# A change to a kernel

A Trainium2 kernel in raw Bass. Each change is traced through the code before it is run; then its result is given, and at the end why.

## The inputs

From the reference program:

~~~python
kernel_name = 'mk_seq_postln_d1_jaxref_r8_6379e1'
_drawn_inputs = setup_inputs
def setup_inputs(seed: int=0):
    np.random.seed(seed)
    _w = jnp.asarray
    def _L0_attn_setup():
        import jax, jax.numpy as jnp
        import numpy as np
        B, S, D_MODEL = (4, 256, 128)
        NUM_HEADS, HEAD_DIM = (16, 64)
        EPS = 1e-06
        key = jax.random.key(seed)
        ks = jax.random.split(key, 6)
        hd = NUM_HEADS * HEAD_DIM
        scale_in = 1.0 / np.sqrt(D_MODEL)
        scale_hd = 1.0 / np.sqrt(hd)
        return {'x': jax.random.normal(ks[0], (B, S, D_MODEL), dtype=jnp.float32), 'w_q': jax.random.normal(ks[1], (D_MODEL, hd), dtype=jnp.float32) * scale_in, 'w_k': jax.random.normal(ks[2], (D_MODEL, hd), dtype=jnp.float32) * scale_in, 'w_v': jax.random.normal(ks[3], (D_MODEL, hd), dtype=jnp.float32) * scale_in, 'w_proj': jax.random.normal(ks[4], (hd, D_MODEL), dtype=jnp.float32) * scale_hd, 'b_proj': jax.random.normal(ks[5], (D_MODEL,), dtype=jnp.float32) * 0.01, 'ln_gamma': jnp.ones((D_MODEL,), dtype=jnp.float32), 'ln_beta': jnp.zeros((D_MODEL,), dtype=jnp.float32)}
    _L0_attn_in = _L0_attn_setup()
    def _L0_ffn_setup():
        import jax, jax.numpy as jnp
        import numpy as np
        DIM = 128
        HIDDEN = 384
        SCALE = 1.0 / 127.0
        def _dequant(w_int, dtype):
            return w_int.astype(dtype) * jnp.asarray(SCALE, dtype)
        key = jax.random.key(seed)
        k_x, k_g, k_u, k_d = jax.random.split(key, 4)
        x = jax.random.normal(k_x, (4, 256, DIM), dtype=jnp.float32)
        w_gate = jax.random.randint(k_g, (HIDDEN, DIM), -127, 128, dtype=jnp.int32)
        w_up = jax.random.randint(k_u, (HIDDEN, DIM), -127, 128, dtype=jnp.int32)
        w_down = jax.random.randint(k_d, (DIM, HIDDEN), -127, 128, dtype=jnp.int32)
        return {'x': x, 'w_gate': w_gate, 'w_up': w_up, 'w_down': w_down}
    _L0_ffn_in = _L0_ffn_setup()
    _d = {'L0_attn_x': _L0_attn_in['x'], 'L0_attn_w_q': _L0_attn_in['w_q'], 'L0_attn_w_k': _L0_attn_in['w_k'], 'L0_attn_w_v': _L0_attn_in['w_v'], 'L0_attn_w_proj': _L0_attn_in['w_proj'], 'L0_attn_b_proj': _L0_attn_in['b_proj'], 'L0_attn_ln_gamma': _L0_attn_in['ln_gamma'], 'L0_attn_ln_beta': _L0_attn_in['ln_beta'], 'L0_ffn_w_gate': _L0_ffn_in['w_gate'], 'L0_ffn_w_up': _L0_ffn_in['w_up'], 'L0_ffn_w_down': _L0_ffn_in['w_down']}
    _x0 = _d['L0_attn_x']
    _d['L0_attn_x'] = jax.random.normal(jax.random.fold_in(jax.random.key(seed), 1), (4, 1024, 128), dtype=_x0.dtype)
    del _x0
    return _d
def setup_inputs(seed=0):
    import zlib
    import numpy as np
    out = dict(_drawn_inputs(seed))
    spreads = {'L0_attn_ln_gamma': (1.0, 0.2), 'L0_attn_ln_beta': (0.0, 0.1)}
    factors = {'L0_attn_b_proj': 6.191}
    for name, (base, spread) in spreads.items():
        noise = np.random.default_rng([zlib.crc32(name.encode()), seed]).standard_normal(out[name].shape)
        drawn = base * np.exp(spread * noise) if base else spread * noise
        out[name] = jnp.asarray(drawn.astype(out[name].dtype))
    for name, factor in factors.items():
        out[name] = (out[name] * factor).astype(out[name].dtype)
    return out
~~~

## The kernel

This version passes the check below. Parts that the changes do not touch are left out, as marked.

~~~python
from contextlib import ExitStack
import concourse.bass as bass
from concourse import mybir
F32 = mybir.dt.float32
F16 = mybir.dt.float16
I32 = mybir.dt.int32
ALU = mybir.AluOpType
ACT = mybir.ActivationFunctionType
AX_X = mybir.AxisListType.X
ROWS = (slice(0, 64), slice(64, 128))
SUM_ROWS = ((slice(0, 32), slice(32, 64)), (slice(64, 96), slice(96, 128)))
def attention_ffn_program(nc, x, w_q, w_k, w_v, w_proj, b_proj, ln_gamma, ln_beta, w_gate, w_up, w_down, out):
    B, S, D = x.shape
    HD = w_q.shape[1]
    HIDDEN = w_gate.shape[0]
    DH = 64
    T = B * S
    TILES = T // 128
    KT = S // 128
    PB = HD // 128
    PAIRS = B * PB
    HB = HIDDEN // 128
    GROUP = 512
    GT = GROUP // 128
    GROUPS = T // GROUP
    STEPS = 2 * KT
    RING = KT
    ADDS = KT - 1
    W_SCALE = 64.0
    Q_SCALE = DH ** -0.5 / W_SCALE
    MAXJ = 2 * KT
    HALF = KT
    assert D == 128 and S == 1024 and DH * 2 == 128 and PB == 8
    with ExitStack() as ctx:
        def sb(name, shape, dt):
            return ctx.enter_context(nc.sbuf_tensor(name, shape, dt))
        def sem(name):
            return ctx.enter_context(nc.semaphore(name))
# ... lines 39 to 59 left out
        inv_dram = nc.dram_tensor("inv_dram", [2, S], F32)
# ... lines 61 to 68 left out
        beta_all = sb("beta_all", [128, D], F32)
        wg_split = sb("wg_split", [128, 2, HB, 128], F16)
        wu_split = sb("wu_split", [128, 2, HB, 128], F16)
        wd_t = sb("wd_t", [128, HB, 128], F32)
        stage = probs[:, :, :, :].rearrange("p r h n -> p (r h n)")
        w_stage = [stage[:, k * HD:(k + 1) * HD] for k in range(3)]
# ... lines 75 to 79 left out
        h_all = w_split[:, :, :, :].rearrange("p j k n -> p (j k n)").bitcast(F32)
        h_buf = [h_all[:, s * HB * GROUP:(s + 1) * HB * GROUP] for s in range(2)]
        x1_hi = [a[0][:, 0:GROUP] for a in (k_hi, m_tile)]
        x1_lo = [a[0][:, GROUP:2 * GROUP] for a in (k_hi, m_tile)]
# ... lines 84 to 91 left out
        EPS = (1e-6, 1e-5, 1e-5)
        eps_tile = [sb(f"eps_tile{k}", [128, 2, GT], F32) for k in range(3)]
        ps = ctx.enter_context(nc.psum_tensor("ps", [128, 4096], F32))
        bank = [ps[:, k * 512:(k + 1) * 512] for k in range(8)]
# ... lines 96 to 105 left out
        down_last = ps[:, 0:GT * 512].rearrange("p (t n) -> p t n", n=512)[:, :, 0:D]
        gate_ps = bank[0:2 * HB:2]
        up_ps = bank[1:2 * HB:2]
        down_ps, turn_ps = bank[6:8]
        x_loaded = [sem(f"x_loaded{b}") for b in range(B)]
# ... lines 111 to 183 left out
        silu_done = sem("silu_done")
        h_ready = sem("h_ready")
        downed = sem("downed")
        r2_ready = sem("r2_ready")
# ... lines 188 to 190 left out
        LAST = PAIRS - 1
        VISITS = {7: range(0, 8), 15: range(8, 16)}
        SPREAD_AT = 7
        TURN_BEFORE = {3: 1, 11: 0}
        RING_USERS = ["K", "Q", "V", "S0", "S1", "S2", "S3", "S4", "S5", "S6", "S7", "SPREAD", "S8", "S9", "S10", "S11",
                      "S12", "S13", "S14", "S15"]
        def ring_of(user):
            return ring_ps[RING_USERS.index(user) % 2]
        def ring_before(user, absent):
            at = RING_USERS.index(user) - 2
            while at >= 0 and RING_USERS[at] in absent:
                at -= 2
            return RING_USERS[at] if at >= 0 else None
        def couple_of(m):
            return couple_ps[(m + m // HALF) % 2]
        SHARED = 3
        BASE_FROM = B
        PREPARE_FROM = PB + 1
        PREPARED = B - 1
        def prepare_step(p):
            at = p.number - PREPARE_FROM
            if 0 <= at < PREPARED * PB:
                return at // PB, at % PB
            return None, None
        def normed_once(g, k):
            return GROUPS // 2 + g % 2 if k and g > GROUPS - 3 else g // 2 + 1
        def adds_to(step):
            return step // KT * ADDS + max(step % KT, 1)
        block = ctx.enter_context(nc.Block())
        class Pair:
            def __init__(self, eng, i, off):
                self.eng, self.i, self.off, self.kept = eng, i, off, {}
            def times(self, n, more=0):
                if isinstance(self.i, int):
                    return (2 * self.i + self.off) * n + more
                if n not in self.kept:
                    self.kept[n] = self.eng.snap(self.i * (2 * n))
                return self.kept[n] + (self.off * n + more)
            def second(self, n, more=0):
                if isinstance(self.i, int):
                    return (2 * self.i + self.off) // 2 * n + more
                key = ("half", n)
                if key not in self.kept:
                    self.kept[key] = self.eng.snap(self.i * n)
                return self.kept[key] + (self.off // 2 * n + more)
            def batch(self, n, more=0):
                if isinstance(self.i, int):
                    return (2 * self.i + self.off) // PB * n + more
                return self.eng.snap((self.i + self.off // 2) // (PB // 2) * n + more)
            def step(self, by):
                other = Pair(self.eng, self.i, self.off + by)
                other.kept = self.kept
                return other
            def batch_cols(self):
                if isinstance(self.i, int):
                    b = (2 * self.i + self.off) // PB
                    return slice(b * S, (b + 1) * S)
                return bass.ds(self.eng.snap((self.i + self.off // 2) // (PB // 2) * S), S)
            def cols(self):
                if isinstance(self.i, int):
                    g = 2 * self.i + self.off
                    return slice(g * GROUP, (g + 1) * GROUP)
                return bass.ds(self.times(GROUP), GROUP)
            @property
            def number(self):
                return 2 * self.i + self.off if isinstance(self.i, int) else None
            @property
            def begin(self):
                return isinstance(self.i, int) and 2 * self.i + self.off < 1
            @property
            def early(self):
                return isinstance(self.i, int) and 2 * self.i + self.off < 2
            @property
            def parity(self):
                return self.off % 2
        def over_pairs(eng, pair, last_pair):
            for number in range(LAST):
                pair(Pair(eng, 0, number), min(number, 2), False)
            last_pair(Pair(eng, 0, LAST))
        def split_tiles(a):
            return a.rearrange("p (t d) -> p t d", d=D)
# ... lines 272 to 277 left out
            def load_x(b):
                sp.dma_start(x_tok[:, b * S:(b + 1) * S].rearrange("p (t d) -> p t d", d=D), x_t[b])\
                  .then_inc(x_loaded[b], 16)
# ... lines 281 to 293 left out
            def fetch_wp(m):
                if m >= 2:
                    sp.wait_ge(projected, m - 1)
                sp.dma_start(wp_slot[m % 2][:, :], w_proj[m % PB * 128:(m % PB + 1) * 128, :])\
                  .then_inc(wp_here[m % 2], 16)
            def fetch_sums(q):
                sp.wait_ge(sum_kept, q + 1)
                if q:
                    sp.wait_ge(inverted, q)
                for c in range(2):
                    for h in range(2):
                        row = SUM_ROWS[c][h].start
                        sp.dma_start(sum_t[ROWS[c], h, :], row_sum[row:row + 1, :].rearrange("a (p t) -> a p t", p=64))\
                          .then_inc(sum_t_here, 16)
            def spread_inverse(q):
                sp.wait_ge(inverted, q + 1)
                if q:
                    sp.wait_ge(inv_here, 32 * q)
                sp.dma_start(inv_dram.rearrange("h (p t) -> p h t", p=128), inv_t[:, :, :]).then_inc(inv_in_dram, 16)
                sp.wait_ge(inv_in_dram, 16 * (q + 1))
                if q:
                    sp.wait_ge(o_normed, q)
                for h in range(2):
                    sp.dma_start(row_inv[ROWS[h], :], inv_dram[h:h + 1, :].to_broadcast([64, S]))\
                      .then_inc(inv_here, 16)
            def place_max(n, c):
                sp.wait_ge(m_rows, 2 * n + c + 1)
                if n < 2:
                    sp.wait_ge(padded, 3)
                else:
                    sp.wait_ge(scores, STEPS * (n - 1))
                for h in range(2):
                    sp.dma_start(m_tile[n % 2][64 * h:64 * h + 1, c * GROUP:(c + 1) * GROUP]
                                 .rearrange("a (t n) -> a t n", n=128),
                                 max_rows[c][KT // 2 * h:KT // 2 * (h + 1), :]).then_inc(m_here[n % 2], 16)
# ... lines 329 to 411 left out
            def add_x(g):
                cols = slice(g * GROUP, (g + 1) * GROUP)
                tiles = split_tiles(y_tok[:, cols])
                pool.wait_ge(t_ready, g + 1)
                pool.tensor_tensor(tiles, tiles, gamma_all[:, :].unsqueeze(1).to_broadcast([128, GT, D]), ALU.mult)\
                    .then_inc(gamma_done, 1)
                pool.wait_ge(gamma_done, g + 1)
                pool.wait_ge(x_based, B - 1)
                pool.tensor_tensor(y_tok[:, cols], y_tok[:, cols], x_tok[:, cols], ALU.add).then_inc(r1_ready, 1)
            def groups():
                for g in range(GROUPS + 1):
                    if g == 3:
                        add_x(GROUPS - 2)
                    if g in (4, 5):
                        rstd_of(GROUPS - 6 + g, 1, 1)
                    if g == 4:
                        add_x(GROUPS - 1)
                    if g >= 1:
                        rstd_of(g - 1, 1, 2)
                    if g == 2:
                        rstd_of(GROUPS - 2, 2, 0)
# ... lines 433 to 436 left out
        def _(act):
            for k, w in enumerate((w_q, w_k)):
                act.dma_start(w0_stage[:, k, :], w[:, 0:128]).then_inc(w0_loaded, 16)
            def split_w(at, k):
                act.wait_ge(qkv_loaded[k], 16)
                act.activation(w_stage[k], w_stage[k], ACT.Copy, scale=W_SCALE).then_inc(w_scaled, 1)
                act.wait_ge(w_scaled, at + 1)
                act.activation(w_split[:, 1:, 2 * k, :], w_stage[k].rearrange("p (j n) -> p j n", n=128)[:, 1:, :],
                               ACT.Copy).then_inc(w_high, 1)
            def split_x(b):
                act.wait_ge(x_turned, b + 1)
                act.activation(x_split[:, b, 0, :], x_ps[b], ACT.Copy).then_inc(x_high, 1)
            def keep_q(n, src):
                act.wait_ge(q_proj, n.times(1, 1))
                act.activation(q_hi[n.parity][:, :], src, ACT.Copy, scale=Q_SCALE).then_inc(q_high, 1)
            def keep_k(n, src, first=False):
                act.wait_ge(k_proj, n.times(1, 1))
                if not first:
                    act.wait_ge(scores, n.times(STEPS, -STEPS))
                act.activation(k_hi[n.parity][:, :], src, ACT.Copy, scale=1 / W_SCALE).then_inc(k_high, 1)
            def keep_v(n, src, first=False):
                act.wait_ge(v_proj, n.times(1, 1))
                if not first:
                    act.wait_ge(weighed, n.times(STEPS, -STEPS))
                act.activation(v_slot[n.parity][:, :, :], src.rearrange("p (t n) -> p t n", n=128), ACT.Copy,
                               scale=1 / W_SCALE).then_inc(v_kept, 1)
            def keep_max_rows(n, c):
                act.wait_ge(m_turned, 2 * n.number + c + 1)
                if n.number:
                    before = n.number - 1
                    act.wait_ge(m_here[before % 2], before // 2 * 64 + 32 * (c + 1))
                act.activation(max_rows[c][:, :], turned_ps[c][0:KT, 0:128], ACT.Copy).then_inc(m_rows, 1)
# ... lines 469 to 481 left out
            def keep_o(q, c, first):
                act.wait_ge(weighed, q.times(STEPS, (c + 1) * KT))
                if not first and c == 0:
                    act.wait_ge(o_normed, q.times(1, -1))
                act.activation(o_raw[q.parity][:, c * GROUP:(c + 1) * GROUP], o_ps[c], ACT.Copy).then_inc(o_kept, 1)
            def split_sum(q, c, last=False):
                act.wait_ge(summed, q.times(2 * ADDS, (c + 1) * ADDS))
                if last:
                    act.wait_ge(summed_late, (c + 1) * ADDS)
                if not q.begin:
                    act.wait_ge(sum_spread, q.times(1))
                act.activation(sum_split[:, 0, c, :, :], prob_sum[q.parity][:, c, :, :], ACT.Copy).then_inc(sum_high, 1)
            def keep_sum(q, src, first):
                act.wait_ge(sum_spread, q.times(1, 1))
                if not first:
                    act.wait_ge(sum_t_here, q.times(64))
                act.activation(row_sum[:, :], src[:, 0:GROUP], ACT.Copy).then_inc(sum_kept, 1)
# ... lines 499 to 521 left out
            def keep_ffn():
                for k, w_t in enumerate((wg_split[:, 0, :, :], wu_split[:, 0, :, :], wd_t[:, :, :])):
                    act.wait_ge(ffn_turned, k + 1)
                    act.activation(w_t, ffn_ps[k].rearrange("p (j n) -> p j n", n=128), ACT.Copy,
                                   scale=1.0 if k == 2 else W_SCALE).then_inc(ffn_kept, 1)
# ... lines 527 to 585 left out
            def turn_kept(g):
                act.wait_ge(x1_turned, g + 1)
                act.activation(x1_hi[g % 2], turn_ps, ACT.Copy).then_inc(x1_high, 1)
            def silu(g, j):
                act.wait_ge(gated, g * HB + j + 1)
                if g:
                    act.wait_ge(h_ready, (g - 1) * HB + j + 1)
                act.activation(sil[j], gate_ps[j], ACT.Silu, scale=1 / W_SCALE).then_inc(silu_done, 1)
            def groups():
# ... lines 595 to 613 left out
        def _(pe):
            pe.wait_ge(made, 4)
            def turn_x(b):
                pe.wait_ge(x_loaded[b], 16)
                for t in range(KT):
                    cols = slice((b * KT + t) * D, (b * KT + t + 1) * D)
                    mm = pe.transpose(x_ps[b][:, t * 128:(t + 1) * 128], x_tok[:, cols], ident[:, :])
                mm.then_inc(x_turned, 1)
            def turn_ffn(k):
                for j in range(HB):
                    mm = pe.transpose(ffn_ps[k][:, j * 128:(j + 1) * 128], ffn_f[k][:, j * 128:(j + 1) * 128],
                                      ident[:, :])
                mm.then_inc(ffn_turned, 1)
            def project(w, x_hl, k, dst, done):
                for t in range(3):
                    project_pass(w, x_hl, k, dst, t, done)
            def project_pass(w, x_hl, k, dst, t, done):
                wp, xp = ((2 * k, 1), (2 * k + 1, 0), (2 * k, 0))[t]
                for c in range(2):
                    mm = pe.matmul(dst[:, c * 512:(c + 1) * 512], w[:, wp, :], x_hl[:, xp, c * 512:(c + 1) * 512],
                                   start=t == 0, stop=t == 2)
                if t == 2:
                    mm.then_inc(done, 1)
            def project_values(w, x_hl, dst):
                for t in range(KT):
                    for i, (wp, xp) in enumerate(((4, 1), (5, 0), (4, 0))):
                        mm = pe.matmul(dst[:, t * 128:(t + 1) * 128], x_hl[:, xp, t * 128:(t + 1) * 128],
                                       w[:, wp, :], start=i == 0, stop=i == 2)
                mm.then_inc(v_proj, 1)
# ... lines 643 to 690 left out
                                   k_hi[n.parity][ROWS[h], half * 512:(half + 1) * 512], start=True, stop=True)
                mm.then_inc(max_scores, 1)
            def turn_max(n, c):
                pe.wait_ge(m_joined, n.times(2, c + 1))
                pe.matmul(turned_ps[c][0:64, 0:128], max16[:, :], neg_ident[:, :], start=True, stop=True)\
                  .then_inc(m_turned, 1)
            def score(p, step, absent):
                s, c, kt = p.parity, step // KT, step % KT
                dst = ring_of(f"S{step}")
                keys, queries = slice(kt * 128, (kt + 1) * 128), slice(c * 512, (c + 1) * 512)
                ring_free(p, f"S{step}", absent)
                if step == 0:
                    pe.wait_ge(q_low, p.times(1, 1))
                    pe.wait_ge(k_low, p.times(1, 1))
                for t, (k, q) in enumerate(((k_hi, q_hi), (k_lo, q_hi), (k_hi, q_lo))):
                    for h in range(2):
                        pe.matmul(dst[:, h * 512:(h + 1) * 512], k[s][ROWS[h], keys], q[s][ROWS[h], queries],
                                  start=t == 0, stop=False)
                if kt == 0:
                    pe.wait_ge(m_here[s], p.second(64, 32 * (c + 1)))
                for h in range(2):
                    mm = pe.matmul(dst[:, h * 512:(h + 1) * 512], ones[ROWS[h], :], m_tile[s][ROWS[h], queries],
                                   start=False, stop=True)
                mm.then_inc(scores, 1)
            def weigh(p, step, first, last):
                c, kt = step // KT, step % KT
                pe.wait_ge(exped, p.times(STEPS, step + 1))
                if kt == 0 and c == 0:
                    pe.wait_ge(v_kept, p.times(1, 1))
                if kt == 0 and c == 0:
                    pe.wait_ge(row_max, p.times(MAXJ, MAXJ - 1))
                if kt == 0 and c == 1:
                    pe.wait_ge(row_max, p.times(MAXJ, MAXJ if last else MAXJ + HALF - 1))
                for h in range(2):
                    mm = pe.matmul(o_ps[c][ROWS[h], :], v_slot[p.parity][:, kt, ROWS[h]], probs[:, kt, h, :],
                                   start=kt == 0, stop=kt == KT - 1)
                mm.then_inc(weighed, 1)
            def spread_sum(q, dst):
                pe.wait_ge(sum_high, q.times(2, 2))
                pe.wait_ge(sum_low, q.times(2, 2))
                for part in (1, 0):
                    for c in range(2):
                        for h in range(2):
                            mm = pe.matmul(dst[SUM_ROWS[c][h], 0:GROUP], ones[:, 0:32], sum_split[:, part, c, h, :],
                                           start=part == 1, stop=part == 0)
                mm.then_inc(sum_spread, 1)
            def project_o(q, dst):
                pe.wait_ge(o_normed, q.times(1, 1))
                pe.wait_ge(wp_here[q.parity], q.second(16, 16))
                for t in range(KT):
                    mm = pe.matmul(dst[:, t * D:(t + 1) * D], o_norm[:, t * 128:(t + 1) * 128],
                                   wp_slot[q.parity][:, :], start=True, stop=True)
                mm.then_inc(projected, 1)
            start = Pair(pe, 0, 0)
            pe.wait_ge(x_loaded[0], 16)
            for t in range(KT):
                mm = pe.transpose(x_ps[0][:, t * 128:(t + 1) * 128], x_tok[:, t * D:(t + 1) * D], ident[:, :])
                if t == KT // 2 - 1:
                    mm.then_inc(x0_turned, 1)
            mm.then_inc(x_turned, 1)
            w0, x0 = w_split[:, 0, :, :], x_split[:, 0, :, :]
            def first_project(k, dst, c, done):
                half = slice(c * 512, (c + 1) * 512)
                for t, (wp, xp) in enumerate(((2 * k, 0), (2 * k + 1, 0), (2 * k, 1))):
                    if t == 0:
                        pe.wait_ge(w0_high, 1)
                        pe.wait_ge(x0_high, c + 1)
                    if t == 1:
                        pe.wait_ge(w0_low, 1)
                    if t == 2 or k == 1:
                        pe.wait_ge(x0_low, c + 1)
                    mm = pe.matmul(dst[:, half], w0[:, wp, :], x0[:, xp, half], start=t == 0, stop=t == 2)
                mm.then_inc(done, 1)
            def first_couple(m):
                qt, half = m % (HALF // 2), m // (HALF // 2)
                if m >= 2:
                    pe.wait_ge(row_max, m - 1)
                for h in range(2):
                    mm = pe.matmul(couple_of(m)[:, h * 512:(h + 1) * 512], q_hi[0][ROWS[h], qt * 128:(qt + 1) * 128],
                                   k_hi[0][ROWS[h], half * 512:(half + 1) * 512], start=True, stop=True)
                mm.then_inc(max_scores, 1)
            first_project(0, head_q, 0, head_half)
            first_project(1, head_k, 0, head_half)
            first_project(1, head_k, 1, k_proj)
            w1 = w_split[:, 1, :, :]
            for m in range(HALF):
                if m == 0:
                    pe.wait_ge(head_kept, 2)
                if m == HALF // 2:
                    pe.wait_ge(k_high, 1)
                first_couple(m)
                if m == 1:
                    first_project(0, head_q, 1, q_proj)
                if m == 4:
                    pe.wait_ge(w_high, 1)
                    pe.wait_ge(w_low, 1)
                    pe.wait_ge(k_low, 1)
                if 4 <= m <= 6:
                    project_pass(w1, x0, 1, ring_of("K"), m - 4, k_proj)
                if m == 6:
                    pe.wait_ge(w_high, 2)
                    pe.wait_ge(w_low, 2)
                    pe.wait_ge(q_low, 1)
                    project_pass(w1, x0, 0, ring_of("Q"), 0, q_proj)
            project_pass(w1, x0, 0, ring_of("Q"), 1, q_proj)
            turn_max(start, 0)
            project_pass(w1, x0, 0, ring_of("Q"), 2, q_proj)
            pe.wait_ge(row_max, HALF)
            pe.wait_ge(w0_low, 2)
            project_values(w0, x0, head_v)
            pe.wait_ge(ffn_cast, 3)
            turn_ffn(0)
            pe.wait_ge(m_rows, 1)
            turn_ffn(1)
            pe.wait_ge(v_kept, 1)
            turn_ffn(2)
            pe.wait_ge(w_low, 3)
            pe.wait_ge(padded, 3)
            pe.wait_ge(consts, 1)
            def pair(p, behind, last):
                n, q, r = p.step(1), p.step(-1), p.step(-2)
                absent = ("K", "Q", "V") if last else () if behind else ("V",)
                if not last:
                    w_n, x_n = w_split[:, n.number % PB, :, :], x_split[:, n.number // PB, :, :]
                if not last and behind:
                    if n.number >= PB:
                        pe.wait_ge(x_high, n.number // PB)
                        pe.wait_ge(x_low, n.number // PB)
                    ring_free(p, "K", absent)
                    project(w_n, x_n, 1, ring_of("K"), k_proj)
                    ring_free(p, "Q", absent)
                    project(w_n, x_n, 0, ring_of("Q"), q_proj)
                if last:
                    turn(0)
                if behind == 2:
                    pe.wait_ge(o_kept, p.times(2))
                    pe.wait_ge(m_rows, p.times(2, 1))
                    project_o(r, late)
                if not last and behind:
                    ring_free(p, "V", absent)
                    project_values(w_n, x_n, ring_of("V"))
                for step in range(STEPS):
                    if step < KT:
                        max_tiles(p, HALF + step)
                    elif not last:
                        max_tiles(n, step - KT)
                    score(p, step, absent)
                    for old in VISITS.get(step, ()):
                        if old in TURN_BEFORE and not (last and old >= KT):
                            turn_max((p, n)[old // KT], TURN_BEFORE[old])
                            if old < KT and 1 <= p.number < B:
                                turn_x(p.number)
                        weigh(p, old, behind == 0, last)
                    if step == SPREAD_AT and last:
                        turn(1)
                    if step == SPREAD_AT and not behind:
                        pe.wait_ge(w_high, 3)
                        pe.wait_ge(w_low, 3)
                        ring_free(p, "SPREAD", absent)
                        project_values(w_n, x_n, ring_of("SPREAD"))
                    if step == SPREAD_AT and behind:
                        ring_free(p, "SPREAD", absent)
                        spread_sum(q, ring_of("SPREAD"))
            end = Pair(pe, 0, LAST)
            def turn(g):
                pe.wait_ge(x1_ready, g + 1)
                if g:
                    pe.wait_ge(x1_low, g)
                else:
                    pe.wait_ge(m_rows, 2 * PAIRS - 1)
                if g == 1:
                    pe.wait_ge(m_rows, 2 * PAIRS)
                for t in range(GT):
                    tile = (g * GT + t) * D
                    mm = pe.transpose(turn_ps[:, t * 128:(t + 1) * 128], y_tok[:, tile:tile + D], ident[:, :])
                mm.then_inc(x1_turned, 1)
            def gate_up(g, j):
                if j == 0:
                    pe.wait_ge(x1_high, g + 1)
                    pe.wait_ge(x1_low, g + 1)
                if g:
                    pe.wait_ge(h_ready, (g - 1) * HB + j + 1)
                for w_t, dst in ((wg_split, gate_ps), (wu_split, up_ps)):
                    if g == 0 and j == 2 and dst is up_ps:
                        pe.wait_ge(sum_kept, PAIRS)
                    for t, (wp, x1) in enumerate(((0, x1_hi), (1, x1_hi), (0, x1_lo))):
                        mm = pe.matmul(dst[j], w_t[:, wp, j, :], x1[g % 2], start=t == 0, stop=t == 2)
                mm.then_inc(gated, 1)
            def down(g):
                pe.wait_ge(h_ready, (g + 1) * HB)
                if g:
                    pe.wait_ge(r2_ready, g)
                for t in range(GT):
                    for j in range(HB):
                        mm = pe.matmul(down_ps[:, t * D:(t + 1) * D],
                                       h_buf[g % 2][:, j * GROUP + t * 128:j * GROUP + (t + 1) * 128],
                                       wd_t[:, j, :], start=j == 0, stop=j == HB - 1)
                mm.then_inc(downed, 1)
            def last_down(g):
                for j in range(HB):
                    pe.wait_ge(h_ready, g * HB + max(j, 1) + 1)
                    for t in range(GT):
                        mm = pe.matmul(bank[t][:, 0:D], h_buf[g % 2][:, j * GROUP + t * 128:j * GROUP + (t + 1) * 128],
                                       wd_t[:, j, :], start=j == 0, stop=j == HB - 1)
                        if j == HB - 1 and t % 2:
                            mm.then_inc(downed, 1)
            def groups():
                gate_up(0, 0)
                gate_up(0, 1)
                project_o(end.step(-1), beside)
                spread_sum(end, last_spread)
                pe.wait_ge(o_kept, 2 * PAIRS)
                gate_up(0, 2)
                for g in range(1, GROUPS):
                    gate_up(g, 0)
                    if g == 1:
                        pe.wait_ge(y_added, LAST)
                    if g + 1 < GROUPS:
                        turn(g + 1)
                    down(g - 1)
                    if g == 2:
                        project_o(end, late)
                    gate_up(g, 1)
                    if g == 2:
                        pe.wait_ge(y_added, PAIRS)
                    gate_up(g, 2)
                last_down(GROUPS - 1)
            over_pairs(pe, pair, lambda p: pair(p, 2, True))
            groups()
        @block.vector
        def _(dve):
            for s in range(2):
                dve.memset(m_tile[s][:, :], 0.0).then_inc(padded, 1)
            dve.memset(max16[:, :], 0.0).then_inc(padded, 1)
            def split_x(b):
                dve.wait_ge(x_high, b)
                dve.tensor_tensor(x_split[:, b, 1, :], x_ps[b], x_split[:, b, 0, :], ALU.subtract).then_inc(x_low, 1)
            def part_q(n, src):
                dve.wait_ge(q_high, n.times(1, 1))
                dve.scalar_tensor_tensor(out=q_lo[n.parity][:, :], in0=src, scalar=Q_SCALE, in1=q_hi[n.parity][:, :],
                                         op0=ALU.mult, op1=ALU.subtract).then_inc(q_low, 1)
            def part_k(n, src):
                dve.wait_ge(k_high, n.times(1, 1))
                dve.scalar_tensor_tensor(out=k_lo[n.parity][:, :], in0=src, scalar=1 / W_SCALE,
                                         in1=k_hi[n.parity][:, :], op0=ALU.mult, op1=ALU.subtract).then_inc(k_low, 1)
            def first_max(m):
                dve.wait_ge(max_scores, m + 1)
                dve.tensor_reduce(tile_max[0][:, m % (HALF // 2)::KT // 2, m // (HALF // 2)],
                                  couple_of(m).rearrange("p (h n) -> p h n", h=2), AX_X, ALU.max).then_inc(row_max, 1)
            def max_tiles(n, m):
                at = m % HALF
                dve.wait_ge(max_scores, n.times(MAXJ, m + 1))
                dve.tensor_reduce(tile_max[m // HALF][:, at // 2::KT // 2, at % 2],
                                  couple_of(m).rearrange("p (h n) -> p h n", h=2), AX_X, ALU.max).then_inc(row_max, 1)
            def join_max(n, c, first=False):
                dve.wait_ge(row_max, n.times(MAXJ, HALF * (c + 1)))
                if first:
                    dve.wait_ge(padded, 3)
                else:
                    dve.wait_ge(m_turned, n.times(2, c))
                dve.tensor_reduce(max16[:, 0:KT], tile_max[c][:, :, :], AX_X, ALU.max).then_inc(m_joined, 1)
            def invert(q, first=False):
                dve.wait_ge(sum_t_here, q.times(64, 64))
                if not first:
                    dve.wait_ge(inv_in_dram, q.times(16))
                dve.reciprocal(inv_t[:, :, :], sum_t[:, :, :]).then_inc(inverted, 1)
            def split_sum(q, c):
                dve.wait_ge(sum_high, q.times(2, c + 1))
                dve.tensor_tensor(sum_split[:, 1, c, :, :], prob_sum[q.parity][:, c, :, :], sum_split[:, 0, c, :, :],
                                  ALU.subtract).then_inc(sum_low, 1)
            def norm_o(r, first=False):
                dve.wait_ge(inv_here, r.times(32, 32))
                dve.wait_ge(o_kept, r.times(2, 2))
                if not first:
                    dve.wait_ge(projected, r.times(1))
                dve.tensor_tensor(o_norm[:, :], o_raw[r.parity][:, :], row_inv[:, :], ALU.mult).then_inc(o_normed, 1)
            def add_y(q, src):
                dve.wait_ge(projected, q.times(1, 1))
                y = y_tok[:, q.batch_cols()]
                dve.tensor_tensor(y, src, y, ALU.add).then_inc(y_added, 1)
            start = Pair(dve, 0, 0)
            dve.wait_ge(w0_high, 1)
            dve.scalar_tensor_tensor(out=w_split[:, 0, 1:5:2, :], in0=w0_stage[:, 0:2, :], scalar=W_SCALE,
                                     in1=w_split[:, 0, 0:4:2, :], op0=ALU.mult, op1=ALU.subtract).then_inc(w0_low, 1)
            for c in range(2):
                half = slice(c * GROUP, (c + 1) * GROUP)
                dve.wait_ge(x0_high, c + 1)
                dve.tensor_tensor(x_split[:, 0, 1, half], x_ps[0][:, half], x_split[:, 0, 0, half], ALU.subtract)\
                   .then_inc(x0_low, 1)
            dve.wait_ge(w0_high, 2)
            dve.scalar_tensor_tensor(out=w_split[:, 0, 5, :], in0=w0_stage[:, 2, :], scalar=W_SCALE,
                                     in1=w_split[:, 0, 4, :], op0=ALU.mult, op1=ALU.subtract).then_inc(w0_low, 1)
            for m in range(HALF):
                first_max(m)
                if m == 3:
                    part_k(start, head_k)
                if m == 5:
                    part_q(start, head_q)
            join_max(start, 0, True)
            def ffn_lows():
                for k, w_t in enumerate((wg_split, wu_split)):
                    dve.wait_ge(ffn_kept, k + 1)
                    dve.scalar_tensor_tensor(out=w_t[:, 1, :, :], in0=ffn_ps[k].rearrange("p (j n) -> p j n", n=128),
                                             scalar=W_SCALE, in1=w_t[:, 0, :, :], op0=ALU.mult, op1=ALU.subtract)\
                       .then_inc(ffn_low, 1)
            def base_x(b):
                tiles = split_tiles(x_tok[:, b * S:(b + 1) * S])
                dve.tensor_tensor(tiles, tiles, beta_all[:, :].unsqueeze(1).to_broadcast([128, KT, D]), ALU.add)\
                   .then_inc(x_based, 1)
            def pair(p, behind, last):
                n, q, r = p.step(1), p.step(-1), p.step(-2)
                batch, prepared = prepare_step(p)
                part_k(n, ring_of("K"))
                part_q(n, ring_of("Q"))
                if not behind:
                    ffn_lows()
                if p.number == 2:
                    dve.wait_ge(y_begun, B + 1)
                if behind == 2:
                    add_y(r, late)
                for m in range(MAXJ):
                    max_tiles(p if m < HALF else n, (m + HALF) % MAXJ)
                    if m == 7:
                        join_max(p, 1)
                    if m == 7 and behind:
                        split_sum(q, 1)
                    if m == 7 and 1 <= p.number < B:
                        split_x(p.number)
                    if m == 7 and BASE_FROM <= p.number < BASE_FROM + B - 1:
                        base_x(p.number - BASE_FROM + 1)
                    if m == 7 and prepared == 0:
                        stats_of(2 * batch, 0)
                        stats_of(2 * batch + 1, 0)
                    if m == 7 and prepared == 2:
                        scale_gamma(batch)
                    if m == 7 and prepared == 3:
                        add_x(batch)
                    if m == 7 and prepared == 4:
                        stats_of(2 * batch, 1)
                        stats_of(2 * batch + 1, 1)
                    if m == 11 and behind:
                        invert(q, behind == 1)
                join_max(n, 0)
                split_sum(p, 0)
                if behind:
                    norm_o(q, behind == 1)
            def last_pair(p):
                q, r = p.step(-1), p.step(-2)
                turn_low(0)
                add_y(r, late)
                for m in range(HALF, MAXJ):
                    max_tiles(p, m)
                join_max(p, 1)
                split_sum(q, 1)
                dve.sem_inc(summed_late, SHARED)
                for c in range(2):
                    tot = prob_sum[p.parity][:, c, 1:2, :]
                    for kt in range(1, KT):
                        done = c * ADDS + kt
                        if done <= SHARED:
                            continue
                        if done == SHARED + 1:
                            dve.wait_ge(summed, p.times(2 * ADDS, SHARED))
                        dve.wait_ge(exped, p.times(STEPS, c * KT + kt + 1))
                        if kt == 1:
                            dve.wait_ge(sum_low, p.times(2, -2))
                            a = probs[:, 0, 1:2, :]
                        else:
                            dve.wait_ge(summed_late, done - 1)
                            a = tot
                        dve.tensor_tensor(tot, a, probs[:, kt, 1:2, :], ALU.add).then_inc(summed_late, 1)
                        if done == 8:
                            invert(q)
                        if done == 9:
                            turn_low(1)
                norm_o(q)
                split_sum(p, 0)
                split_sum(p, 1)
            def stats_of(g, k):
                tiles = split_tiles(r2_buf[g % 2] if k == 2 else y_tok[:, g * GROUP:(g + 1) * GROUP])
                if k == 1:
                    dve.wait_ge(r1_ready, g + 1)
                if k == 2:
                    dve.wait_ge(r2_ready, g + 1)
                if k == 0:
                    dve.wait_ge(y_added, (g // 2 + 1) * PB)
                if k < 2 and g >= 2:
                    dve.wait_ge((t_ready, x1_ready)[k], g - 1)
                for t in range(GT):
                    dve.bn_stats(parts[k][g % 2][:, t, :], tiles[:, t, :]).then_inc(norm_parts[k], 1)
                dve.wait_ge(norm_parts[k], (g + 1) * GT)
                for t in range(GT):
                    end = dve.bn_aggr(mean_var[k][:, g % 2, t, :], parts[k][g % 2][:, t, :])
                end.then_inc(norm_stats[k], 1)
            def scale_gamma(b):
                tiles = split_tiles(y_tok[:, b * S:(b + 1) * S])
                dve.wait_ge(t_ready, 2 * b + 2)
                dve.tensor_tensor(tiles, tiles, gamma_all[:, :].unsqueeze(1).to_broadcast([128, KT, D]), ALU.mult)\
                   .then_inc(gamma_done, 2)
            def add_x(b):
                cols = slice(b * S, (b + 1) * S)
                dve.wait_ge(gamma_done, 2 * b + 2)
                dve.wait_ge(x_based, B - 1)
                dve.tensor_tensor(y_tok[:, cols], y_tok[:, cols], x_tok[:, cols], ALU.add).then_inc(r1_ready, 2)
            def turn_low(g):
                dve.wait_ge(x1_high, g + 1)
                dve.tensor_tensor(x1_lo[g % 2], turn_ps, x1_hi[g % 2], ALU.subtract).then_inc(x1_low, 1)
            def hidden(g, j):
                dve.wait_ge(silu_done, g * HB + j + 1)
                if g >= 2:
                    dve.wait_ge(downed, g - 1)
                cols = slice(j * GROUP, (j + 1) * GROUP)
                dve.scalar_tensor_tensor(out=h_buf[g % 2][:, cols], in0=up_ps[j], scalar=1 / W_SCALE, in1=sil[j],
                                         op0=ALU.mult, op1=ALU.mult).then_inc(h_ready, 1)
            def add_x1(g):
                dve.wait_ge(downed, g + 1)
                if g >= 2:
                    dve.wait_ge(out_ready, g - 1)
                dve.tensor_tensor(r2_buf[g % 2], down_ps, y_tok[:, g * GROUP:(g + 1) * GROUP], ALU.add)\
                   .then_inc(r2_ready, 1)
# ... lines 1111 to 1160 left out
_INS = ['L0_attn_x', 'L0_attn_w_q', 'L0_attn_w_k', 'L0_attn_w_v', 'L0_attn_w_proj', 'L0_attn_b_proj',
        'L0_attn_ln_gamma', 'L0_attn_ln_beta', 'L0_ffn_w_gate', 'L0_ffn_w_up', 'L0_ffn_w_down']
_OUTS = [((4, 1024, 128), 'float32')]
def kernel(**inputs):
# ... lines 1165 to 1170 left out
    for name in _INS:
        a = _np.ascontiguousarray(inputs[name])
        arrays[f"in_{name}_dram"] = a
        args.append(nc.dram_tensor(f"in_{name}_dram", a.shape, _mybir.dt.from_np(a.dtype), kind="ExternalInput").ap())
    for i, (shape, dtype) in enumerate(_OUTS):
        dt = _mybir.dt.from_np(_np.dtype(dtype))
        args.append(nc.dram_tensor(f"out_{i}_dram", shape, dt, kind="ExternalOutput").ap())
# ... lines 1178 to 1181 left out
~~~

## The check

Each version is built for the chip and then run in the instruction-level simulator with its race detector on. The run must end, and the outputs must be finite and agree with the reference within bounds. A version can fail by a data race, a semaphore race, a deadlock, NaN or inf, wrong values, a read of memory that it has not written, or a refusal by the build. The simulator fills memory that was never written with NaN and refuses most reads of bytes that still belong to an earlier tile. The race detector takes semaphore waits and drains, with what follows from them, as order. Queue order serves between TensorE's matmuls and transposes, except in the row-tile case below; on another engine it does not order a compute instruction's write after an earlier compute instruction's read, whatever the distance. It also counts as data races, when nothing orders them, two engines on one PSUM bank and 32-partition quadrant, reads included; two matmuls from different row tiles of one tiling mode into one bank and quadrant; and two Pool instructions in which different Q7 cores both read or both write the same 16 partitions, the cores being counted from each operand's start partition. A wait on an engine's compute instruction covers its earlier compute instructions. Most reads of SBUF or PSUM bytes last written under another tensor's name are refused, padding included.

## Change 1, to the kernel above

~~~diff
--- before.py
+++ after.py
@@ -888,7 +888,7 @@
                 mm.then_inc(downed, 1)
             def last_down(g):
                 for j in range(HB):
-                    pe.wait_ge(h_ready, g * HB + max(j, 1) + 1)
+                    pe.wait_ge(h_ready, g * HB + j + 1)
                     for t in range(GT):
                         mm = pe.matmul(bank[t][:, 0:D], h_buf[g % 2][:, j * GROUP + t * 128:j * GROUP + (t + 1) * 128],
                                        wd_t[:, j, :], start=j == 0, stop=j == HB - 1)
~~~

### Trace

1. The diff has one hunk, in `last_down(g)` on the TensorE queue. The wait before each `j` of the loop changes from `h_ready >= g * HB + max(j, 1) + 1` to `h_ready >= g * HB + j + 1`. It touches semaphore `h_ready`, the matmul destinations `bank[t][:, 0:D]` for `t` in 0..3, and the operand `h_buf[g % 2]`. No buffer, shape or increment changes.

2. Constants. `T = 4 * 1024 = 4096`, `GROUP = 512`, so `GROUPS = 8` and `GT = 4`. `HIDDEN = 384` gives `HB = 3`. The single call is `last_down(GROUPS - 1)`, so `g = 7`. The old waits were 23, 23, 24 for j = 0, 1, 2. The new ones are 22, 23, 24. Only j = 0 differs.

3. Who raises `h_ready`: `hidden(g, j)` on VectorE, with `.then_inc(h_ready, 1)`, one per call. Each call first waits `silu_done >= g * HB + j + 1`. Groups 0..6 make 21 increments. `hidden(7, 0)` gives 22, `hidden(7, 1)` gives 23 and `hidden(7, 2)` gives 24. The VectorE `groups` loop is left out, but the printed consumers (`down` at `(g + 1) * HB`, `gate_up` at `(g - 1) * HB + j + 1`) use that same numbering.

4. Is the data operand ready at j = 0? The matmuls read `h_buf[1][:, 0 + t * 128 : ...]`, columns 0..511, which `hidden(7, 0)` writes through `cols = slice(j * GROUP, (j + 1) * GROUP)`. Count 22 covers exactly that. `wd_t` was written long before. For the stationary operand the lower wait suffices, and for j = 1 and j = 2 the waits 23 and 24 cover columns 512..1023 and 1024..1535. This side closes.

5. Are the destinations free at j = 0? `bank[t]` for t = 0..3 is banks 0, 1, 2, 3. The other users in the FFN groups before `last_down` are `gate_ps = bank[0:2 * HB:2]`, which is banks 0, 2, 4, and `up_ps = bank[1:2 * HB:2]`, which is banks 1, 3, 5. So index 0 owns banks 0 and 1, index 1 owns banks 2 and 3, and index 2 owns banks 4 and 5.
   - Banks 0 and 1: `silu(7, 0)` reads bank 0 and `hidden(7, 0)` reads bank 1. Count 22 is the completion of `hidden(7, 0)`, which itself waited on `silu_done >= 22`. These are closed.
   - Banks 2 and 3: `act.activation(sil[j], gate_ps[j], ACT.Silu, ...)` with j = 1 reads bank 2, and `hidden(7, 1)` reads `up_ps[1]`, bank 3. Their completion is `silu_done = 23` and `h_ready = 23`. Count 22 implies neither.

6. Does another TensorE wait order them? The queue for g = 7 is `gate_up(7, 0)`, then `down(6)` (no `turn`, since `g + 1 < GROUPS` is false), then `gate_up(7, 1)`, `gate_up(7, 2)` and `last_down(7)`. `down(6)` waits `h_ready >= 21` and `r2_ready >= 6`. `gate_up(7, 1)` waits `h_ready >= 20`, and `gate_up(7, 2)` waits `h_ready >= 21`. None of them reaches 23 or concerns `silu_done`. Moreover, `silu(7, 1)` waits `gated >= 23`, raised by `gate_up(7, 1)`, so those reads start only after every wait before `last_down`. The old `max(j, 1)` was the only printed order here.

7. Consequence at j = 0: t = 2 writes `bank[2][:, 0:128]` on 128 partitions with `start=True`, while ScalarE may be reading all 512 columns of bank 2 for `silu(7, 1)`. The t = 3 matmul does the same to bank 3 against VectorE's `hidden(7, 1)`. The Trainium skill's PSUM page states that two engines on one bank and quadrant at once collide, whether or not the bytes match. Here columns 0..127 overlap as well, so it is a plain write after an unordered read on another engine.

8. Remaining places: the `downed` increments stay at j = 2 for odd t, after wait 24, so their count is unchanged. No wait can become unreachable, since 22 is lower than 23 and is produced earlier. Deadlock is excluded.

9. Weighing: the race on banks 2 and 3 exists in the ordering itself, whatever the timing. The matmuls of `gate_up(7, 2)` may delay the write past the reads in one run, but elapsed time is not a wait. Altered values would only follow from an actual overlap, so the unordered access is met first. The forecast is a data race in PSUM between `last_down` at j = 0 and the index-1 readers.

Verdict before the run: it fails with a data race (chance of passing: 4 in 100).

### Result

The version failed with a data race.

~~~text
PsumBankConflict: PSUM bank conflict (core 0): Activation READ(ps) and the earlier PE WRITE(ps) both use PSUM bank 2, partitions 0-31, and nothing orders them: the earlier instruction is PE instruction #8176 and engine Activation is only synchronized with PE instructions through #8167.
Prior Instruction I-16157 :  PE Matmult out=[dt.float32@ps_set+1024:[[4096, 128], [1, 128]]] in=[dt.float32@wd_t_set:[[384, 128], [1, 128]], dt.float32@w_split_set+1792:[[3072, 128], [1, 128]]] start_tensor_calc=True stop_tensor_calc=False tile_size=(128, 128) tile_position=(0, 0) 
Current Instruction I-5510 : ACT Activation wait:S[h_ready]>=20 out=[dt.float32@v_slot0_set+512:[[1024, 128], [1, 512]]] in=[dt.float32@ps_set+1024:[[4096, 128], [1, 512]], 0, 0.015625, 0] func=ActivationFunctionType.Silu  update:S[silu_done]++1
~~~

## Trying a fix

Steps 5 and 7 already found this. PE #8176, `ps_set+1024`, is the j = 0, t = 2 write to bank 2; its moving offset 1792 is 1536 + 256. The Silu waiting `h_ready >= 20` is `silu(7, 1)`, ordered only after PE #8167.

~~~diff
--- before.py
+++ after.py
@@ -891,4 +891,6 @@
                     pe.wait_ge(h_ready, g * HB + j + 1)
                     for t in range(GT):
+                        if j == 0 and t == 2:
+                            pe.wait_ge(h_ready, g * HB + 2)
                         mm = pe.matmul(bank[t][:, 0:D], h_buf[g % 2][:, j * GROUP + t * 128:j * GROUP + (t + 1) * 128],
                                        wd_t[:, j, :], start=j == 0, stop=j == HB - 1)
~~~

The matmuls to banks 0 and 1 still start at count 22, as the change intended. Banks 2 and 3 now wait for 23, which `hidden(7, 1)` posts after waiting for `silu(7, 1)`, so both readers are finished. No increment changes, and `hidden(7, 1)` needs nothing from `last_down`, so no deadlock arises. The four accumulation groups keep separate banks. The remaining risk is an unprinted reader of bank 0 or 1. Chance of passing: 95 in 100.

The patched version passed the check.

The pass confirms that 22 suffices for banks 0 and 1 and 23 for banks 2 and 3, in the simulator only; the patched version was not run on a chip. The patch cures the fault and gives up only the early start on banks 2 and 3. The printed code shows no other place to mend. The cause's "moving offset 1792" is wrong: `h_buf` is the stationary operand, and `wd_t` is the moving one.

## Why change 1 failed

The deciding rule is the check's own: two engines on one PSUM bank and quadrant need an order. Before the change `max(j, 1)` gave it, by waiting for 23 ahead of all four banks. On a chip, the Trainium skill's PSUM page says, overlapping accesses raise `PSUM_COLLISION` and can give wrong data; a `start=True` write that lands before the read also replaces gate values in columns 0 to 127.

The trace in hindsight. The forecast was right. Step 5 decided it: count 22 covers banks 0 and 1 and leaves the index-1 readers of banks 2 and 3 uncovered.

Step 6 has a false reason: "those reads start only after every wait before `last_down`". `silu(7, 1)` is released by `gated >= 23` from `gate_up(7, 1)`, and the `h_ready >= 21` wait of `gate_up(7, 2)` comes later in the TensorE queue. The conclusion stands, since 21 covers nothing of group 7.

Step 9 is too narrow where it says "Altered values would only follow from an actual overlap". A write that ends before `silu(7, 1)` reads also leaves wrong gate values in columns 0 to 127.

Step 3 rested on the left-out VectorE `groups`; the Silu's wait in the message fits its numbering. The failing run settles bank 2. Its message does not name the bank 3 pair with `hidden(7, 1)`, which the patched version orders too.

To carry over. When a wait that guards reused PSUM banks is lowered, list every bank written after it and check that the new count, or another wait ahead of that write, covers the last access to each one by another engine, not only the SBUF operand the count seems to announce.
